# A change to a kernel

A Trainium2 kernel in Tile for eight cores. Each change is traced through the code before it is run; then its result is given, and at the end why.

## The inputs

From the reference program:

~~~python
kernel_name = 'mk_adaln_d1_jaxref_r4_85f897'
~~~

The reference program's inputs, by name, type and shape, before any split over the cores:

~~~text
L0_attn_x: bfloat16 [1, 2048, 1024]
L0_attn_Wq: bfloat16 [1024, 1024]
L0_attn_Wk: bfloat16 [1024, 256]
L0_attn_Wv: bfloat16 [1024, 256]
L0_attn_Wo: bfloat16 [1024, 1024]
L0_ffn_route_w: bfloat16 [8, 1024]
L0_ffn_A: bfloat16 [8, 16, 1024]
L0_ffn_Bw: bfloat16 [8, 1024, 16]
L0_c: bfloat16 [1, 1024]
L0_wmod: bfloat16 [1024, 6144]
~~~

## The kernel

This version passes the check below.

~~~python
from contextlib import ExitStack
import numpy as np
import concourse.bass as bass
from concourse import mybir
F32 = mybir.dt.float32
BF = mybir.dt.bfloat16
FP16 = mybir.dt.float16
U32 = mybir.dt.uint32
ACT = mybir.ActivationFunctionType
ALU = mybir.AluOpType
AX = mybir.AxisListType
ET = mybir.EngineType
PSUM = bass.MemoryType.PSUM
GROUPS = [list(range(8))]
MESH = ("core_a", "core_b", "hbm")
SCALE = 1.0 / float(np.sqrt(32.0))
STAND = 3.3 / (0.7978845608 * 32.0)
NC = 8
CT = 256
TK = 32
def input_shard_spec():
    return {
        "L0_attn_Wq": (None, MESH),
        "L0_attn_Wk": (None, MESH),
        "L0_attn_Wv": (None, MESH),
    }
def _tables():
    import ml_dtypes
    bf = ml_dtypes.bfloat16
    inv = (1.0 / 500000.0 ** (np.arange(0, 32, 2, dtype=np.float32) / 32)).astype(np.float32)
    fr = np.outer(np.arange(2048, dtype=np.float32), inv).astype(np.float32)
    c, s = np.cos(fr), np.sin(fr)
    cc = np.concatenate([c, c], 1).reshape(16, 128, 32).transpose(1, 0, 2)
    ss = np.concatenate([s, s], 1).reshape(16, 128, 32).transpose(1, 0, 2)
    rope = np.stack([cc, ss], 2).reshape(128, 16 * 2 * 32).astype(np.float16)
    eye = np.eye(128, dtype=np.float32)
    i = np.arange(128)
    pm = 0.25 * np.concatenate([i[:, None] // 4 == i[None, :] // 4, i[:, None] % 32 == i[None, :] % 32], 1)
    pm = np.ascontiguousarray(pm).astype(np.float32)
    iota = np.tile(np.arange(8, dtype=np.float32), (128, 1))
    f32c = np.ascontiguousarray(np.concatenate([eye, iota], 1)).astype(np.float32)
    qm = np.where(i[None, :] > i[:, None], -1e30, 0.0)
    dm = np.zeros((128, 4, 128), np.float32)
    for j in range(2):
        for t in range(64):
            dm[64 * j + t, 0, t] = 1.0
            dm[64 * j + t, 1, 64 + t] = 1.0
            dm[64 * j + t, 2, :t] = -1e30
            dm[64 * j + t, 3, :64 + t] = -1e30
    bfc = np.concatenate([dm.reshape(128, 512), eye, qm], 1).astype(bf)
    return dict(rope=rope, pm=pm, f32c=f32c, bfc=bfc, eyeh=eye.astype(np.float16))
def kernel(tc, ins, outs):
    nc = tc.nc
    tb = {k: nc.inline_tensor(v, name="k_" + k) for k, v in _tables().items()}
    with ExitStack() as st:
        _body(tc, nc, ins, outs[0], tb, st)
def _after(tc, inst, dep):
    tc.add_manual_dep(inst.ins, dep.ins.name, mybir.DependencyInfo(
        mybir.DependencyClass.Sync, mybir.DependencyReason.DATA), reason="order")
def _body(tc, nc, ins, out, tb, st):
    x = ins["L0_attn_x"]
    cst = st.enter_context(tc.sbuf_pool(name="cst", bufs=1))
    big = st.enter_context(tc.sbuf_pool(name="big", bufs=1))
    wk = st.enter_context(tc.sbuf_pool(name="wk", bufs=3))
    ppool = st.enter_context(tc.sbuf_pool(name="pp", bufs=6))
    ps_s = st.enter_context(tc.tile_pool(name="ps_s", bufs=2, space=PSUM))
    ps_v = st.enter_context(tc.tile_pool(name="ps_v", bufs=1, space=PSUM))
    ps_m = st.enter_context(tc.tile_pool(name="ps_m", bufs=2, space=PSUM))
    def mm(shape, dt, name):
        return ps_m.tile(shape, dt, tag="mm", name=name)
    hold = [0]
    def take():
        while hold[0] >= 99:
            yield -1
        hold[0] += 1
    def free():
        hold[0] -= 1
    startup = ExitStack()
    startup.enter_context(tc.manual_schedule(engines={ET.PE, ET.Activation, ET.DVE, ET.Pool, ET.SP}))
    nc.scalar.preload_act_table_set("natural_log_exp_and_others")
    pid = nc.sync.partition_id()
    cb_ = cst.tile([128, 8], BF, name="c_in")
    nc.scalar.dma_start(out=cb_[:], in_=ins["L0_c"][0, :].rearrange("(p k) -> p k", k=8))
    pmt = cst.tile([128, 2, 128], F32, name="pmt")
    nc.scalar.dma_start(out=pmt[:].rearrange("p a b -> p (a b)"), in_=tb["pm"][:, :])
    idh = cst.tile([128, 128], FP16, name="idh")
    nc.scalar.dma_start(out=idh[:], in_=tb["eyeh"][:, :])
    wm = big.tile([128, 6, 8, 128], BF, name="wm")
    wmv = ins["L0_wmod"].rearrange("(p k) (m c) -> p k m c", k=8, m=6)
    def load_wm(m):
        return nc.sync.dma_start(out=wm[:, m], in_=wmv[:, :, m, bass.ds(pid * 128, 128)])
    xo = big.tile([128, NC, 256], BF, name="xo")
    xv = x[0].rearrange("(c s) (h d) -> h s c d", c=NC, h=4)
    xa = big.tile([128, NC, 256], BF, name="xa")
    xav = x[0].rearrange("(c r t) (h f) -> r (t h) c f", c=NC, r=8, h=4)
    def load_xa(a, b):
        return nc.sync.dma_start(out=xa[:, a:b, :], in_=xav[bass.ds(pid, 1), :, a:b, :].rearrange("o p c f -> (o p) c f"))
    load_xa(0, 1)
    load_wm(1)
    load_wm(0)
    wqkv = big.tile([128, 8, 192], BF, name="wqkv")
    nc.sync.dma_start(out=wqkv[:, :, 0:128], in_=ins["L0_attn_Wq"].rearrange("(k p) n -> p k n", p=128))
    nc.sync.dma_start(out=wqkv[:, :, 128:160], in_=ins["L0_attn_Wk"].rearrange("(k p) n -> p k n", p=128))
    nc.sync.dma_start(out=wqkv[:, :, 160:192], in_=ins["L0_attn_Wv"].rearrange("(k p) n -> p k n", p=128))
    rope = cst.tile([128, 16, 2, 32], FP16, name="rope")
    nc.sync.dma_start(out=rope[:].rearrange("p t a d -> p (t a d)"), in_=tb["rope"][:, :])
    fc = cst.tile([128, 136], F32, name="fc")
    bfc = cst.tile([128, 768], BF, name="bfc")
    nc.sync.dma_start(out=bfc[:], in_=tb["bfc"][:, :])
    def late0(dep):
        _after(tc, load_xa(1, 4), dep)
        _after(tc, nc.sync.dma_start(out=fc[:], in_=tb["f32c"][:, :]), dep)
        _after(tc, load_xa(4, 8), dep)
    eyef, iota8 = fc[:, 0:128], fc[:, 128:136]
    dm = bfc[:, 0:512].rearrange("p (a b) -> p a b", a=4)
    idb, qmask = bfc[:, 512:640], bfc[:, 640:768]
    wo = big.tile([128, 8, 1024], BF, name="wo")
    an = big.tile([128, 1024], BF, name="an")
    rn = big.tile([8, 1024], BF, name="rn")
    bwn = big.tile([128, 8, 8, 16], BF, name="bwn")
    def late1(dep):
        for m in (2, 4, 3, 5):
            _after(tc, load_wm(m), dep)
        _after(tc, nc.sync.dma_start(out=an[:], in_=ins["L0_ffn_A"].rearrange("e r d -> (e r) d")), dep)
        _after(tc, nc.sync.dma_start(out=rn[:], in_=ins["L0_ffn_route_w"][:, :]), dep)
    def late2(dep):
        for h in range(4):
            _after(tc, nc.sync.dma_start(out=xo[32 * h:32 * h + 32, :, :], in_=xv[h, bass.ds(pid * TK, TK), :, :]), dep)
        wov = ins["L0_attn_Wo"].rearrange("(k p) n -> p k n", p=128)
        bwv = ins["L0_ffn_Bw"].rearrange("e (j p) r -> p e j r", p=128)
        for k in range(8):
            _after(tc, nc.sync.dma_start(out=bwn[:, k], in_=bwv[:, k]), dep)
        for k in range(8):
            _after(tc, nc.sync.dma_start(out=wo[:, k], in_=wov[:, k]), dep)
    q4s = [big.tile([128, 2, 4, 64], FP16, name=f"q4_{c}") for c in range(NC)]
    k4s = [big.tile([128, 2, 2, 64], FP16, name=f"k4_{c}") for c in range(NC)]
    V = big.tile([128, 16, 33], BF, name="V")
    ones = cst.tile([128, 128], F32, name="ones")
    onesh = cst.tile([128, 128], FP16, name="onesh")
    half = cst.tile([128, 2], F32, name="half")
    Lst = cst.tile([128, NC, 8], F32, name="Lst")
    nc.gpsimd.memset(half[:, 0:1], -0.5)
    nc.gpsimd.memset(half[:, 1:2], 0.5)
    nc.gpsimd.memset(onesh[:], 0.0)
    nc.gpsimd.memset(onesh[0:1, :], 1.0)
    wb = cst.tile([128, 192], FP16, name="wb")
    nc.gpsimd.memset(wb[:], 0.0)
    ab = cst.tile([128, 144], FP16, name="ab")
    nc.gpsimd.memset(ab[:], 0.0)
    nc.gpsimd.memset(V[:, :, 32:33], 1.0)
    nc.gpsimd.memset(ones[:], 1.0)
    def init_qk(c):
        nc.gpsimd.memset(q4s[c][:, :, :, 32:64], 0.0)
        nc.gpsimd.memset(k4s[c][:, :, :, 32:33], 1.0)
        nc.gpsimd.memset(k4s[c][:, :, :, 33:64], 0.0)
    kT = big.tile([128, 2048], FP16, name="kT")
    for c in range(NC):
        init_qk(c)
    scs = cst.tile([128, 8, 3], BF, name="scs")
    def silu_c():
        cf = cst.tile([128, 8], F32, name="cf")
        nc.vector.tensor_copy(cf[:], cb_[:])
        ce = cst.tile([128, 8], F32, name="ce")
        nc.scalar.activation(ce[:], cf[:], ACT.Exp, scale=-1.0)
        yield
        nc.vector.tensor_scalar(ce[:], ce[:], 1.0, None, op0=ALU.add)
        nc.vector.reciprocal(ce[:], ce[:])
        nc.vector.tensor_tensor(cf[:], cf[:], ce[:], op=ALU.mult)
        res = cst.tile([128, 8], F32, name="res")
        nc.vector.tensor_copy(scs[:, :, 0], cf[:])
        nc.vector.tensor_tensor(res[:], cf[:], scs[:, :, 0], op=ALU.subtract)
        yield
        nc.vector.tensor_copy(scs[:, :, 1], res[:])
        nc.vector.tensor_tensor(res[:], res[:], scs[:, :, 1], op=ALU.subtract)
        nc.vector.tensor_copy(scs[:, :, 2], res[:])
        yield
    def mods(ms, tag, out_m):
        n = len(ms)
        pm = mm([128, n, 3], F32, "pm" + tag)
        for i, m in enumerate(ms):
            for k in range(8):
                nc.tensor.matmul(pm[:, i, :], lhsT=wm[:, m, k, :], rhs=scs[:, k, :],
                                 start=(k == 0), stop=(k == 7))
        if tag == "a":
            yield
        mod1 = cst.tile([128, n], F32, name="mod1" + tag)
        red = nc.vector.tensor_reduce(mod1[:], pm[:], axis=AX.X, op=ALU.add)
        if tag == "a":
            late0(red)
        mod = cst.tile([128, 8, n], F32, name="mod" + tag)
        with tc.collective(replica_groups=GROUPS, shared_outs=[mod[:]], sems=1, stream="m" + tag) as cc:
            (recv,) = cc.sems
            inc = cc.remote_dma_broadcast_einops(mod[:], mod1[:], remote_sem=recv, repeat="R p f -> S p R f")
            cc.wait_inc(recv, inc, acquire=[mod[:]])
        out_m.update({m: mod[:, :, i] for i, m in enumerate(ms)})
        yield 0
    def ln_stats(srcs, tag, w):
        n = len(srcs)
        st6 = wk.tile([128, n, 6], F32, tag="st6" + tag, name="st6" + tag)
        mv = wk.tile([128, 2, n], F32, tag="mv" + tag, name="mv" + tag)
        for i, src in enumerate(srcs):
            nc.vector.bn_stats(st6[:, i, :], src)
            nc.vector.bn_aggr(mv[:, :, i], st6[:, i, :])
        return mv
    def ln_mean(mv, tag, w):
        n = mv.shape[2]
        pl = mm([128, 2, n], F32, "pl")
        nc.tensor.matmul(pl[:].rearrange("p a n -> p (a n)"), lhsT=pmt[:, w, :], rhs=mv[:].rearrange("p a n -> p (a n)"),
                         start=True, stop=True)
        ms = wk.tile([128, 2, n], F32, tag="ms" + tag, name="ms" + tag)
        nc.vector.tensor_copy(ms[:], pl[:])
        d = wk.tile([128, n], F32, tag="d" + tag, name="d" + tag)
        nc.vector.tensor_tensor(d[:], mv[:, 0, :], ms[:, 0, :], op=ALU.subtract)
        nc.vector.tensor_tensor(d[:], d[:], d[:], op=ALU.mult)
        return ms, d
    def ln_rstd(ms, d, tag, w):
        n = d.shape[1]
        pl2 = mm([128, n], F32, "pl2")
        nc.tensor.matmul(pl2[:], lhsT=pmt[:, w, :], rhs=d[:], start=True, stop=True)
        rs = wk.tile([128, n], F32, tag="rs" + tag, name="rs" + tag)
        nc.vector.scalar_tensor_tensor(rs[:], pl2[:], 1e-5, ms[:, 1, :], op0=ALU.add, op1=ALU.add)
        nc.gpsimd.tensor_tensor(rs[:], rs[:], half[:, 0:1].to_broadcast([128, n]), op=ALU.pow)
        return rs
    def xhat(src, ms, rs, i, tag, eng=None):
        xh = wk.tile([128, 256], FP16, tag="xh" + tag, name="xh" + tag, bufs=8 if tag == "1" else 2)
        (eng or nc.vector).tensor_scalar(xh[:], src, ms[:, 0, i:i + 1], rs[:, i:i + 1], op0=ALU.subtract, op1=ALU.mult)
        return xh
    def xh_transposed(xh, dst, order, act=False):
        pt = mm([128, 2, 128], FP16, "pth")
        for k in range(2):
            nc.tensor.transpose(pt[:, k, :], xh[:, k * 128:(k + 1) * 128], idh[:])
        (nc.scalar.copy if act else nc.vector.tensor_copy)(dst.rearrange("p (h k) t -> p k h t", h=4),
                              pt[:].rearrange("p k (%s) -> p k h t" % order, h=4))
    gathered = set()
    hTg = [big.tile([128, 8, 8, TK], FP16, name=f"hTg{c}") for c in range(NC)]
    hown = [big.tile([128, 8, TK], FP16, name=f"hown{c}") for c in range(NC)]
    def send_h(c):
        g = hTg[c]
        with tc.collective(replica_groups=GROUPS, shared_outs=[g[:]], sems=1, stream=f"h{c % 2}") as cc:
            (recv,) = cc.sems
            inc = cc.remote_dma_broadcast_einops(g[:], hown[c][:], remote_sem=recv, repeat="R p k t -> S p k R t")
            cc.wait_inc(recv, inc, acquire=[g[:]])
        gathered.add(c)
    def ln1(cs, send=True):
        n = len(cs)
        t = "n%d" % n
        st6 = wk.tile([128, n, 6], F32, tag="st6" + t, name="st6" + t)
        mv = wk.tile([128, 2, n], F32, tag="mv" + t, name="mv" + t)
        for i, c in enumerate(cs):
            nc.vector.bn_stats(st6[:, i, :], xa[:, c, :])
            nc.vector.bn_aggr(mv[:, :, i], st6[:, i, :])
            yield 1
        ms, d = ln_mean(mv, t, 0)
        yield 2
        rs = ln_rstd(ms, d, t, 0)
        yield 2
        if cs[0] == 4:
            nb = wk.tile([128, n], F32, tag="nb", name="nb")
            nc.vector.scalar_tensor_tensor(nb[:], ms[:, 0, :], -1.0, rs[:], op0=ALU.mult, op1=ALU.mult)
            xhs = []
            for i, c in enumerate(cs):
                xh = wk.tile([128, 256], FP16, tag="xh1", name="xh1", bufs=8)
                nc.scalar.activation(xh[:], xa[:, c, :], ACT.Identity, scale=rs[:, i:i + 1], bias=nb[:, i:i + 1])
                xhs.append(xh)
                yield 1
        else:
            xhs = [xhat(xa[:, c, :], ms, rs, i, "1") for i, c in enumerate(cs)]
        yield 2
        for i, c in enumerate(cs):
            xh_transposed(xhs[i], hown[c][:], "t h", cs[0] == 4)
            if send:
                send_h(c)
            yield 1
    P = {}
    M2 = {}
    def prep_post():
        def gate(raw, name):
            sg = cst.tile([128, 8], F32, name=name + "_s")
            nc.vector.tensor_scalar(sg[:], raw, 0.0, 2.0, op0=ALU.is_ge, op1=ALU.mult)
            mg = cst.tile([128, 8], F32, name=name + "_m")
            nc.vector.tensor_scalar(mg[:], raw, -1.0, None, op0=ALU.mult)
            nc.vector.tensor_tensor(mg[:], mg[:], raw, op=ALU.max)
            nc.vector.tensor_scalar(mg[:], mg[:], 0.25, None, op0=ALU.max)
            nc.vector.tensor_scalar(sg[:], sg[:], -1.0, None, op0=ALU.add)
            nc.vector.tensor_tensor(mg[:], mg[:], sg[:], op=ALU.mult)
            return mg
        arr = big.tile([128, 8, 136], BF, name="arr")
        pa = mm([128, 8, 128], BF, "pa")
        for k in range(8):
            nc.tensor.transpose(pa[:, k, :], an[:, k * 128:(k + 1) * 128], idb)
        nc.scalar.copy(arr[:, :, 0:128], pa[:])
        yield 1
        pr = mm([128, 8, 8], BF, "pr")
        for k in range(8):
            nc.tensor.transpose(pr[:, k, :], rn[:, k * 128:(k + 1) * 128], idb[0:8, 0:8])
        nc.vector.tensor_copy(arr[:, :, 128:136], pr[:])
        yield 2
        ga = gate(M2[2], "ga")
        gab = big.tile([128, 256], F32, name="gab")
        yield from take()
        pg = mm([128, 256], F32, "pg")
        for h in range(4):
            dg = wk.tile([128, 2, 128], F32, tag="dg", name="dg")
            for k in range(2):
                nc.scalar.activation(dg[:, k, :], eyef, ACT.Copy, scale=ga[:, h * 2 + k:h * 2 + k + 1])
            yield 2
            nc.tensor.matmul(pg[32 * h:32 * h + 32, :], lhsT=ones[:, 0:32], rhs=dg[:].rearrange("p a b -> p (a b)"),
                             start=True, stop=True, tile_position=(0, 32 * h), skip_group_check=True)
        nc.vector.tensor_copy(gab[:], pg[:])
        free()
        yield 1
        cb1 = cst.tile([128, 8], F32, name="cb1")
        nc.vector.tensor_scalar(cb1[:], M2[4], 1.0, None, op0=ALU.add)
        sbh = cst.tile([128, 8], FP16, name="sbh")
        nc.vector.tensor_copy(sbh[:], M2[3])
        ar = big.tile([128, 8, 144], FP16, name="ar")
        rf = wk.tile([128, 8, 8], F32, tag="rf", name="rf")
        nc.vector.tensor_tensor(rf[:], arr[:, :, 128:136], cb1[:].unsqueeze(2).to_broadcast([128, 8, 8]), op=ALU.mult)
        nc.vector.tensor_copy(ar[:, :, 128:136], rf[:])
        nc.vector.tensor_tensor(ar[:, :, 136:144], rf[:], ar[:, :, 128:136], op=ALU.subtract)
        for k in range(8):
            if k % 2:
                nc.scalar.activation(ar[:, k, 0:128], arr[:, k, 0:128], ACT.Copy, scale=cb1[:, k:k + 1])
            else:
                nc.vector.tensor_scalar(ar[:, k, 0:128], arr[:, k, 0:128], cb1[:, k:k + 1], None, op0=ALU.mult)
            if k % 2 == 1:
                yield 1
        yield 1
        pb_ = mm([1, 136], F32, "pbias")
        for k in range(8):
            nc.tensor.matmul(pb_[:], lhsT=sbh[:, k:k + 1], rhs=arr[:, k, :], start=(k == 0), stop=(k == 7))
        abf = cst.tile([1, 136], F32, name="abf")
        nc.vector.tensor_copy(abf[:], pb_[:])
        nc.vector.tensor_copy(ab[0:1, 0:136], abf[:])
        nc.vector.tensor_tensor(ab[0:1, 136:144], abf[:, 128:136], ab[0:1, 128:136], op=ALU.subtract)
        yield 1
        gb = gate(M2[5], "gb")
        bwr = big.tile([128, 8, 8, 16], BF, name="bwr")
        for j in range(8):
            nc.vector.tensor_scalar(bwr[:, j], bwn[:, :, j, :], gb[:, j:j + 1], None, op0=ALU.mult)
            if j % 2 == 1:
                yield 1
        yield 2
        pb = mm([128, 8, 128], BF, "pb")
        for j in range(8):
            nc.tensor.transpose(pb[:, j, :], bwr[:, j].rearrange("p e r -> p (e r)"), idb)
        bwg = big.tile([128, 1024], BF, name="bwg")
        nc.vector.tensor_copy(bwg[:], pb[:].rearrange("p a b -> p (a b)"))
        P.update(gab=gab, ar=ar, ab=ab, bwg=bwg)
        yield 1
    qT = big.tile([128, 2, 2048], FP16, name="qT")
    wf = big.tile([128, 8, 192], FP16, name="wf")
    kap = cst.tile([128, 1], F32, name="kap")
    def fold_wqkv(M):
        ca1 = cst.tile([128, 8], F32, name="ca1")
        nc.vector.tensor_scalar(ca1[:], M[1], 1.0, None, op0=ALU.add)
        sah = cst.tile([128, 8], FP16, name="sah")
        nc.vector.tensor_copy(sah[:], M[0])
        stand_scale()
        for k in (5, 7, 6, 4, 3, 2, 1, 0):
            if k % 3 == 2:
                nc.scalar.activation(wf[:, k, :], wqkv[:, k, :], ACT.Copy, scale=ca1[:, k:k + 1])
            else:
                nc.vector.tensor_scalar(wf[:, k, :], wqkv[:, k, :], ca1[:, k:k + 1], None, op0=ALU.mult)
        yield
        pb = mm([1, 192], F32, "pbq")
        for k in range(8):
            nc.tensor.matmul(pb[:], lhsT=sah[:, k:k + 1], rhs=wqkv[:, k, :], start=(k == 0), stop=(k == 7))
        nc.vector.tensor_copy(wb[0:1, :], pb[:])
    def stand_scale():
        sq = cst.tile([128, 8, 32], F32, name="sq")
        s1 = cst.tile([128, 1], F32, name="s1")
        nc.scalar.activation(sq[:], wqkv[:, :, 128:160], ACT.Square, accum_out=s1[:])
        pk = mm([128, 1], F32, "pkap")
        nc.tensor.matmul(pk[:], lhsT=ones[:], rhs=s1[:], start=True, stop=True)
        nc.vector.tensor_copy(kap[:], pk[:])
        nc.gpsimd.tensor_tensor(kap[:], kap[:], half[:, 1:2], op=ALU.pow)
        nc.gpsimd.tensor_scalar(kap[:], kap[:], -STAND, None, op0=ALU.mult)
    def exact_block0():
        q4, k4 = q4s[0], k4s[0]
        pt = mm([128, 3, 128], FP16, "pt0")
        for p in range(2):
            nc.tensor.transpose(pt[:, p, :], q4[:, 0, 2 * p:2 * p + 2, :].rearrange("p h d -> p (h d)"), idh[:])
        nc.tensor.transpose(pt[:, 2, :], k4[:, 0].rearrange("p j d -> p (j d)"), idh[:])
        qk0 = wk.tile([128, 3, 128], FP16, tag="qk0", name="qk0")
        nc.vector.tensor_copy(qk0[:], pt[:])
        yield 1
        mx = wk.tile([128, 2, 2], F32, tag="mx", name="mx")
        s0t = ps_s.tile([128, 2, 2, CT], F32, tag="s", name="s00")
        pdd = [s0t[:, j, :, 0:128] for j in range(2)]
        for j in range(2):
            nc.tensor.matmul(pdd[j], lhsT=idb, rhs=qmask.unsqueeze(1).to_broadcast([128, 2, 128]),
                             start=True, stop=False, skip_group_check=True)
        for p in range(2):
            for j in range(2):
                nc.tensor.matmul(pdd[j][:, p, :], lhsT=qk0[64 * j:64 * j + 32, p, :],
                                 rhs=qk0[64 * j:64 * j + 32, 2, :], start=False, stop=True,
                                 tile_position=(64 * j, 0), skip_group_check=True)
        yield 1
        for j in range(2):
            nc.vector.tensor_reduce(mx[:, :, j], pdd[j], axis=AX.X, op=ALU.max)
        nc.vector.tensor_scalar(q4[:, 0, :, 32], mx[:].rearrange("p a j -> p (a j)"), -1.0, None, op0=ALU.mult)
    first_mm = {}
    def qkv(c):
        q4, k4 = q4s[c], k4s[c]
        yield from take()
        ps = mm([128, 2, 192], F32, "qkv")
        def rope_of(b0, n):
            bs = slice(b0, b0 + n)
            t0 = c * 2 + b0
            A = wk.tile([128, 2, 5, 32], FP16, tag="rA", name="rA")
            B = wk.tile([128, 2, 5, 32], FP16, tag="rB", name="rB")
            src = ps[:, bs, 0:160].rearrange("p b (h d) -> p b h d", d=32)
            nc.vector.tensor_tensor(A[:, bs], src, rope[:, t0:t0 + n, 0, :].unsqueeze(2).to_broadcast([128, n, 5, 32]), op=ALU.mult)
            nc.vector.tensor_tensor(B[:, bs], src, rope[:, t0:t0 + n, 1, :].unsqueeze(2).to_broadcast([128, n, 5, 32]), op=ALU.mult)
            nc.vector.tensor_tensor(q4[:, bs, :, 0:16], A[:, bs, 0:4, 0:16], B[:, bs, 0:4, 16:32], op=ALU.subtract)
            nc.vector.tensor_tensor(q4[:, bs, :, 16:32], A[:, bs, 0:4, 16:32], B[:, bs, 0:4, 0:16], op=ALU.add)
            def kb(t, lo):
                return t[:, bs, 4:5, lo:lo + 16].to_broadcast([128, n, 2, 16])
            nc.vector.tensor_tensor(k4[:, bs, :, 0:16], kb(A, 0), kb(B, 16), op=ALU.subtract)
            nc.vector.tensor_tensor(k4[:, bs, :, 16:32], kb(A, 16), kb(B, 0), op=ALU.add)
            (nc.scalar.copy if c < 4 else nc.vector.tensor_copy)(V[:, t0:t0 + n, 0:32], ps[:, bs, 160:192])
        def stand_of(b0, n):
            l1 = wk.tile([128, 2, 4], F32, tag="l1", name="l1")
            nc.vector.tensor_reduce(l1[:, b0:b0 + n], q4[:, b0:b0 + n, :, 0:32], axis=AX.X, op=ALU.add,
                                    apply_absolute_value=True)
            nc.vector.tensor_scalar(q4[:, b0:b0 + n, :, 32], l1[:, b0:b0 + n], kap[:, 0:1], None, op0=ALU.mult)
        for b in range(2):
            for k in range(8):
                i = nc.tensor.matmul(ps[:, b, :],
                                     lhsT=hTg[c][:, k, 4 * b:4 * b + 4, :].rearrange("p r t -> p (r t)"),
                                     rhs=wf[:, k, :], start=(k == 0), stop=False)
                if c not in first_mm:
                    first_mm[c] = i
                if c == 0 and k % 2 == 1 and k < 7:
                    yield 1
            nc.tensor.matmul(ps[:, b, :], lhsT=onesh[:], rhs=wb[:], start=False, stop=True)
            if c == 0:
                rope_of(b, 1)
                if b == 1:
                    stand_of(1, 1)
                    free()
                    yield 2
                    yield from exact_block0()
                    hold[0] += 1
            elif b == 1:
                rope_of(0, 2)
                stand_of(0, 2)
            if b == 1:
                free()
            if c == 0 or b == 1:
                yield 1
        yield 4
        pq = mm([128, 3, 256], FP16, "pq")
        for b in range(2):
            for p in range(2):
                nc.tensor.transpose(pq[:, p, b * 128:(b + 1) * 128],
                                    q4[:, b, 2 * p:2 * p + 2, :].rearrange("p h d -> p (h d)"), idh[:])
            nc.tensor.transpose(pq[:, 2, b * 128:(b + 1) * 128], k4[:, b].rearrange("p j d -> p (j d)"), idh[:])
        nc.vector.tensor_copy(kT[:, c * CT:(c + 1) * CT], pq[:, 2, :])
        (nc.scalar.copy if c < 4 else nc.vector.tensor_copy)(qT[:, :, c * CT:(c + 1) * CT], pq[:, 0:2, :])
        yield 1
    ctx = {}
    cgs = {}
    def emit_S(stp):
        c, kb = stp["k"]
        off = max(0, kb - 2 * c) * 128
        s = ps_s.tile([128, 2, 2, CT], F32, tag="s", name="s")
        diag = kb >= 2 * c
        if diag:
            for t in range(2):
                for j in range(2):
                    r = slice(64 * j, 64 * j + 64)
                    nc.tensor.matmul(s[:, j, :, off:off + 128], lhsT=dm[r, t, :],
                                     rhs=dm[r, 2 + t, :].unsqueeze(1).to_broadcast([64, 2, 128]),
                                     start=(t == 0), stop=False, tile_position=(64 * j, 0), skip_group_check=True)
        for j in range(2):
            nc.tensor.matmul(s[:, j, :, off:], lhsT=kT[64 * j:64 * j + 33, kb * 128:(kb + 1) * 128],
                             rhs=qT[64 * j:64 * j + 33, :, c * CT + off:(c + 1) * CT],
                             start=not diag, stop=True, tile_position=(64 * j, 0), skip_group_check=True)
        Pt = ppool.tile([128, 2, 2, CT], BF, tag="P", name="P")
        nc.scalar.activation(Pt[:, :, :, off:], s[:, :, :, off:], ACT.Exp, scale=SCALE)
        stp["P"] = Pt
    def emit_PV(stp):
        c, kb = stp["k"]
        if kb == 0:
            ctx[c] = [ps_v.tile([128, 2, 2, 2, 33], F32, tag=f"pv{t}", name=f"pv{t}") for t in range(2)]
        pvs = ctx[c]
        Pt = stp["P"]
        for j in range(2):
            for p in range(2):
                for b in range(max(0, kb - 2 * c), 2):
                    for t in range(2):
                        r = slice(64 * t, 64 * t + 64)
                        nc.tensor.matmul(pvs[t][:, j, p, b, :], lhsT=Pt[r, j, p, b * 128:(b + 1) * 128], rhs=V[r, kb, :],
                                         start=(kb == 0 and j == 0 and b == 0 and p == 0), stop=(kb == 2 * c + b),
                                         tile_position=(64 * t, 0), skip_group_check=True)
        if kb < 2 * c + 1:
            return
        pa = wk.tile([128, 2, 2, 2, 33], F32, tag="pva", name="pva")
        nc.vector.tensor_copy(pa[:], pvs[0][:])
        pv = wk.tile([128, 2, 2, 2, 33], F32, tag="pvs", name="pvs")
        nc.vector.tensor_tensor(pv[:], pvs[1][:], pa[:], op=ALU.add)
        ctxn = wk.tile([128, 2, 2, 2, 32], BF, tag="ctxn", name="ctxn")
        L = Lst[:, c, :].rearrange("p (j q b) -> p j q b", j=2, q=2)
        nc.gpsimd.tensor_copy(L, pv[:, :, :, :, 32])
        rc = wk.tile([128, 2, 2, 2], F32, tag="rc", name="rc")
        nc.vector.reciprocal(rc[:], pv[:, :, :, :, 32])
        for j in range(2):
            nc.vector.tensor_tensor(ctxn[:, :, :, j, :].rearrange("t b p d -> t p b d"), pv[:, j, :, :, 0:32],
                                    rc[:, j].unsqueeze(3).to_broadcast([128, 2, 2, 32]), op=ALU.mult)
        ctx[c] = ctxn
    def send_ctx(c):
        ctxn = ctx[c]
        pc = mm([128, CT], BF, "pc")
        for b in range(2):
            nc.tensor.transpose(pc[:, b * 128:(b + 1) * 128], ctxn[:, b].rearrange("p a b d -> p (a b d)"), idb)
        ctxT = wk.tile([128, 8, TK], BF, tag="ctxT", name="ctxT")
        nc.vector.tensor_copy(ctxT[:].rearrange("p s t -> p (s t)"), pc[:])
        cg = big.tile([128, 8, TK], BF, name=f"cg{c}")
        with tc.collective(replica_groups=GROUPS, shared_outs=[cg[:]], sems=1, stream=f"a{c % 2}") as cc:
            (recv,) = cc.sems
            inc = cc.remote_dma_broadcast_einops(cg[:], ctxT[:], remote_sem=recv, rearrange="R p S t -> S p R t")
            cc.wait_inc(recv, inc, acquire=[cg[:]])
        cgs[c] = cg
    def post(c):
        cg = cgs[c]
        gab, ar, ab, bwg = P["gab"], P["ar"], P["ab"], P["bwg"]
        yield from take()
        w = mm([128, 256], F32, "w")
        for r in range(8):
            for n in range(4):
                nc.tensor.matmul(w[32 * n:32 * n + 32, :], lhsT=cg[:, r, :], rhs=wo[:, r, n * 256:(n + 1) * 256],
                                 start=(r == 0), stop=(r == 7), tile_position=(0, 32 * n), skip_group_check=True)
        x1 = wk.tile([128, 256], F32, tag="x1", name="x1")
        nc.vector.tensor_tensor(x1[:], w[:], gab[:], op=ALU.mult)
        free()
        (nc.vector if c == NC - 1 else nc.gpsimd).tensor_tensor(x1[:], x1[:], xo[:, c, :], op=ALU.add)
        mv = ln_stats([x1[:]], "2", 1)
        yield 3
        ms, d = ln_mean(mv, "2", 1)
        yield 2
        rs = ln_rstd(ms, d, "2", 1)
        xh = xhat(x1[:], ms, rs, 0, "2")
        yield 3
        h2 = wk.tile([128, 8, TK], FP16, tag="h2", name="h2")
        xh_transposed(xh, h2[:], "h t")
        yield 2
        pr = mm([TK, 144], F32, "pr2")
        for k in range(8):
            nc.tensor.matmul(pr[:], lhsT=h2[:, k, :], rhs=ar[:, k, :], start=(k == 0), stop=False)
        nc.tensor.matmul(pr[:], lhsT=onesh[:, 0:TK], rhs=ab[:], start=False, stop=True)
        lg = wk.tile([TK, 16], F32, tag="lg", name="lg")
        nc.vector.tensor_copy(lg[:, 8:16], pr[:, 136:144])
        nc.vector.tensor_tensor(lg[:, 0:8], pr[:, 128:136], lg[:, 8:16], op=ALU.add)
        m8 = wk.tile([TK, 8], F32, tag="m8", name="m8")
        nc.vector.max(m8[:], lg[:, 0:8])
        i8 = wk.tile([TK, 8], U32, tag="i8", name="i8")
        nc.vector.max_index(i8[:], m8[:], lg[:, 0:8])
        ix = wk.tile([TK, 1], F32, tag="ix", name="ix")
        nc.vector.tensor_copy(ix[:], i8[:, 0:1])
        rw = wk.tile([TK, 8], F32, tag="rw", name="rw")
        nc.vector.tensor_scalar(rw[:], iota8[0:TK], ix[:, 0:1], m8[:, 0:1], op0=ALU.is_equal, op1=ALU.mult)
        wh = wk.tile([TK, 8, 16], BF, tag="wh", name="wh")
        nc.vector.tensor_tensor(wh[:], pr[:, 0:128].rearrange("p (e r) -> p e r", r=16),
                                rw[:].unsqueeze(2).to_broadcast([TK, 8, 16]), op=ALU.mult)
        yield 4
        pw = mm([128, TK], BF, "pw")
        nc.tensor.transpose(pw[:], wh[:].rearrange("p e r -> p (e r)"), idb[0:TK, 0:TK])
        whT = wk.tile([128, TK], BF, tag="whT", name="whT")
        nc.vector.tensor_copy(whT[:], pw[:])
        yield 2
        po = mm([128, 256], F32, "po")
        for n in range(4):
            nc.tensor.matmul(po[32 * n:32 * n + 32, :], lhsT=whT[:], rhs=bwg[:, n * 256:(n + 1) * 256],
                             start=True, stop=True, tile_position=(0, 32 * n), skip_group_check=True)
        x2 = wk.tile([128, 256], BF, tag="x2", name="x2")
        nc.vector.tensor_tensor(x2[:], po[:], x1[:], op=ALU.add)
        og = big.tile([128, 8, 256], BF, name=f"og{c % 4}", tag=f"og{c % 4}")
        with tc.collective(replica_groups=GROUPS, shared_outs=[og[:]], sems=1, stream=f"o{c % 2}") as cc:
            (recv,) = cc.sems
            inc = cc.remote_dma_broadcast_einops(og[:], x2[:], remote_sem=recv, repeat="R p f -> S p R f")
            cc.wait_inc(recv, inc, acquire=[og[:]])
        for h in range(4):
            eng = nc.scalar if (c == NC - 1 and h % 2) else nc.sync
            eng.dma_start(out=out[0, c * CT:(c + 1) * CT, h * 256:(h + 1) * 256].rearrange("(r t) d -> t r d", t=TK),
                          in_=og[32 * h:32 * h + 32])
        yield 1
    def run(*gens):
        for g in gens:
            for _ in g:
                pass
    l0 = ln1([0], send=False)
    l1 = ln1([1, 2, 3], send=False)
    sc = silu_c()
    M1 = {}
    mg = mods((0, 1), "a", M1)
    next(l0)
    next(sc)
    next(l0)
    next(sc)
    next(l0)
    next(sc)
    next(l0)
    next(mg)
    next(mg)
    run(l0)
    send_h(0)
    run(fold_wqkv(M1))
    junk = ps_v.tile([128, 512], F32, tag="pv0", name="junk")
    for _ in range(4):
        nc.tensor.matmul(junk[:, 0:384], lhsT=idh[:], rhs=wqkv[:, 0:2, :].rearrange("p a b -> p (a b)"),
                         start=True, stop=True)
    next(l1)
    next(l1)
    next(l1)
    q0 = qkv(0)
    for n in range(40):
        if next(q0, None) is None:
            break
        if n in (3, 5, 7, 8, 9, 10):
            next(l1)
        if n in (8, 9, 10):
            send_h(n - 7)
    run(l1)
    startup.close()
    tc.no_sync_barrier()
    steps = [dict(k=(c, kb)) for c in range(NC) for kb in range(2 * c + 2)]
    tasks = [("l4", lambda: ln1([4, 5, 6, 7])), ("q1", lambda: qkv(1)), ("mb", lambda: mods((2, 4, 3, 5), "b", M2)),
             ("q2", lambda: qkv(2)), ("q3", lambda: qkv(3)), ("q4", lambda: qkv(4)), ("pp", prep_post),
             ("q5", lambda: qkv(5)), ("p0", lambda: post(0)),
             ("p1", lambda: post(1)), ("q6", lambda: qkv(6)), ("p2", lambda: post(2)), ("p3", lambda: post(3)),
             ("q7", lambda: qkv(7)), ("p4", lambda: post(4)), ("p5", lambda: post(5)), ("p6", lambda: post(6))]
    sent = {}
    done = {"q0"}
    active = []
    LA = 2
    pe = [0.0]
    mm0 = nc.tensor.matmul
    def startable(name, i):
        if name[0] == "q":
            return int(name[1:]) in gathered
        if name[0] == "p" and name != "pp":
            return "pp" in done and sent.get(int(name[1:]), 10 ** 6) + 4 <= i
        return True
    def cost():
        return 0
    def advance(a, i):
        try:
            d = next(a[1])
            a[2] = i + abs(d)
            return d
        except StopIteration:
            active.remove(a)
            done.add(a[0])
    def fill(i, budget):
        n = 0
        while n < budget:
            k = 0
            while k < len(tasks) and len(active) < 3:
                if startable(tasks[k][0], i):
                    nm, f = tasks.pop(k)
                    active.append([nm, f(), i])
                else:
                    k += 1
                    if k > 2:
                        break
            a = next((a for a in active if a[2] <= i), None)
            if a is None:
                return
            if advance(a, i) != -1:
                n += 1
    def force(name):
        if name[0] == "q" and int(name[1:]) not in gathered:
            force("l1" if int(name[1:]) < 4 else "l4")
        while name not in done:
            a = next((a for a in active if a[0] == name), None)
            if a is None:
                k = next(k for k, t in enumerate(tasks) if t[0] == name)
                nm, f = tasks.pop(k)
                a = [nm, f(), 0]
                active.append(a)
            blocked = advance(a, 0) == -1
            for o in list(active):
                if o is not a and (blocked or o[0] == "l4"):
                    advance(o, 0)
    late1(first_mm[0])
    fill(0, 1)
    emitted = 0
    for i, s in enumerate(steps):
        c = s["k"][0]
        while emitted < min(len(steps), i + 1 + LA):
            force("q%d" % steps[emitted]["k"][0])
            if steps[emitted]["k"] == (2, 0):
                late2(first_mm[2])
            emit_S(steps[emitted])
            emitted += 1
        look = 3 if c < 2 else 7
        force("q%d" % steps[min(i + look, len(steps) - 1)]["k"][0])
        fill(i, 2)
        emit_PV(s)
        if i + 1 == len(steps) or steps[i + 1]["k"][0] != c:
            send_ctx(c)
            sent[c] = i
    active.insert(0, ["p7", post(NC - 1), 0])
    i = len(steps) + 4
    while active or tasks:
        fill(i, 1)
        for a in list(active):
            if advance(a, i) == -1:
                continue
        i += 1
~~~

## The check

Each version is built for the chip and then run in the instruction-level simulator with its race detector on. The run must end, and the outputs must be finite and agree with the reference within bounds. A version can fail by a data race, a semaphore race, a deadlock, NaN or inf, wrong values, a read of memory that it has not written, or a refusal by the build. The simulator fills memory that was never written with NaN and refuses most reads of bytes that still belong to an earlier tile. Tile gives a tile its slot at its first write; tiles of one tag take their slots in the order in which the code first writes them, while other ready work may be reordered; a deadlock over slots is found when the kernel is built.

## Change 1, to the kernel above

~~~diff
--- before.py
+++ after.py
@@ -70,7 +70,7 @@
         return ps_m.tile(shape, dt, tag="mm", name=name)
     hold = [0]
     def take():
-        while hold[0] >= 99:
+        while hold[0] >= 1:
             yield -1
         hold[0] += 1
     def free():
@@ -625,6 +625,7 @@
     run(l1)
     startup.close()
     tc.no_sync_barrier()
+    st.enter_context(tc.manual_schedule(engines={ET.PE, ET.Activation, ET.DVE, ET.Pool, ET.SP}))
     steps = [dict(k=(c, kb)) for c in range(NC) for kb in range(2 * c + 2)]
     tasks = [("l4", lambda: ln1([4, 5, 6, 7])), ("q1", lambda: qkv(1)), ("mb", lambda: mods((2, 4, 3, 5), "b", M2)),
              ("q2", lambda: qkv(2)), ("q3", lambda: qkv(3)), ("q4", lambda: qkv(4)), ("pp", prep_post),
~~~

### Trace

1. The diff.
 - Hunk 1: `while hold[0] >= 99` becomes `>= 1`. It touches no buffer directly; it shifts when `qkv`, `prep_post` and `post` get past `take()`, and so the order in which code is emitted.
 - Hunk 2: a second `manual_schedule` over PE, Activation, DVE, Pool and SP, kept by `st` until the end. It touches every tag of the steady part, among them `mm` (2), `s` (2), `pv0`/`pv1` (1), `P` (6), and the `wk` tags (3, but `xh2` 2).

2. Can `take()` spin forever? Only `prep_post` keeps a hold across yields (`pg`, four `yield 2`). `qkv(c>=1)` and `post` reach `free()` without a yield. q0 balances to 0: take, free, `hold[0] += 1`, free. A -1 sets `a[2] = i + 1`, so `fill` moves on, and `force` advances the others when blocked. Closed.

3. `mm` in written order: `pg` keeps one slot; every other `mm` tile is read by code emitted before the next yield. At most two are live, so the tag closes. `s` is read by the Exp right behind it; three P tiles are live of 6.

4. Is anything read before its load is written down? `bwn` is loaded by `late2`, emitted when step 6, (2,0), is emitted at i=4. `prep_post` starts at i=4 and reads `bwn` much later. Closed.

5. With engines kept in written order, a tile waiting for a slot stalls its whole engine. Does any `wk` tag have more live tiles than slots? `xhat` uses `bufs=8 if tag == "1" else 2`, so `xh2` has two. Each `post` writes xh on DVE, does `yield 3`, then reads it in PE transposes. `fill` permits three active posts, so timing decides.

6. The trips by hand. i=0: force q1 pulls l4 along, then mb finishes. i=3: q2 is forced and pp enters. i=6: q3 is forced and q4 enters. i=7: pp takes the hold. q5 gets -1 from i=9 and q6 from i=13. i=15: pp frees, and q5 runs. pp's remaining yields fall at 16–22, then 23, 24, 25, 26 and 28; it ends at i=29.

7. i=29: p0, p1 and p2 start together. First parts: p0 at 29, p1 and p2 at 30. xh is written by p0 at 34, p1 and p2 at 35; p0's transposes come at 37. p2's xh stalls DVE until then. Does PE need DVE in between? Steps 35–37 are inside c=5 (30–41): only S, Exp and PV, all on PE and ACT. p0's `pt` slot comes from a `pl2` whose reader precedes the stalled xh. PE reaches the transposes, so this burst clears.

8. Next burst. p0 ends at 46 and p3 enters; p1 ends at 47 and q7 enters; p2 ends at 48 and p4 enters, with p3's first part at 48. At i=49 `force("q7")` (step 56 is c=7) finishes q7, and p5 enters since `sent[5]` = 41 and 45 <= 49. p4 and p5 do first parts at 49. Means: p3 at 51, p4 and p5 at 52. xh: p3 at 53, p4 and p5 at 54. p3's transposes: i=56.

9. At i=54 p3's and p4's xh fill both slots; p5's xh is the third. DVE waits for p3's transposes of i=56. What does PE meet first? Step 55 ends c=6 (42–55). There `emit_PV` emits `nc.vector.tensor_copy(pa[:], pvs[0][:])`, the add, the reciprocal and the ctxn multiplies, all on DVE behind p5's xh. `send_ctx(6)` then emits `nc.tensor.transpose(pc[...], ctxn...)` on PE, ahead of p3's transposes.

10. The cycle: p5's xh (DVE) waits for a slot; the slot waits for p3's transposes (PE); those stand behind the `pc` transposes; those need ctxn (DVE), behind p5's xh. p4's xh is released later still, at 57. The second `manual_schedule` makes PE and DVE issue in written order, so neither engine steps around. Before the change other ready work could be reordered past the waiting xh.

11. Remaining places: x1 has three live of 3. At the end only p6 and p7 overlap. The collectives are emitted in the same order on all cores and add no cycle of their own.

12. Ranking: the `xh2` cycle is fixed by written order, independent of timing, and is a slot deadlock that the build finds before any data is compared. The forecast is a deadlock. The remaining doubt is a slip in the hand count of the trips.

Verdict before the run: it deadlocks (chance of passing: 12 in 100).

### Result

The version deadlocked.

~~~text
concourse.bass_interp.DeadlockException: Deadlock detected!
Tile xh2_2723 (needed by I-2724, InstTensorScalarPtr from kernel.py::226) is waiting for a slot of tag 'xh2' (without tag= or offset=, a tile's tag is its name) of pool 'wk' (bufs=2); all of that tag's slots are held by xh2_2688, xh2_2716.
If the tiles on a line above must be live at the same time, raise bufs= for their tag or give some of them another tag.
Core 0, ins I-2755, InstTensorCopy from kernel.py::501 deadlocked waiting for instruction I-2724, InstTensorScalarPtr from kernel.py::226 to start in instruction I-2755
Core 0, ins I-2757, InstTensorTensor from kernel.py::503 deadlocked waiting for instruction I-2755, InstTensorCopy from kernel.py::501 to complete in instruction I-2757
Core 0, ins I-2759, InstTensorCopy from kernel.py::506 deadlocked waiting for instruction I-2757, InstTensorTensor from kernel.py::503 to complete in instruction I-2759
Core 0, ins I-2761, InstReciprocal from kernel.py::508 deadlocked waiting for instruction I-2757, InstTensorTensor from kernel.py::503 to complete in instruction I-2761
Core 0, ins I-2762, InstTensorTensor from kernel.py::510 deadlocked waiting for instruction I-2761, InstReciprocal from kernel.py::508 to complete in instruction I-2762
Core 0, ins I-2762, InstTensorTensor from kernel.py::510 deadlocked waiting for instruction I-2757, InstTensorTensor from kernel.py::503 to complete in instruction I-2762
Core 0, ins I-2763, InstTensorTensor from kernel.py::510 deadlocked waiting for instruction I-2761, InstReciprocal from kernel.py::508 to complete in instruction I-2763
Core 0, ins I-2763, InstTensorTensor from kernel.py::510 deadlocked waiting for instruction I-2757, InstTensorTensor from kernel.py::503 to complete in instruction I-2763
Core 0, ins I-2763, InstTensorTensor from kernel.py::510 deadlocked waiting for instruction I-2762, InstTensorTensor from kernel.py::510 to start in instruction I-2763
Core 0, ins I-2765, InstMatmult from kernels/tile
~~~

## Trying a fix

Steps 9 and 10 found it: xh2_2724's slot request is tile xh2_2723, written by I-2724; xh2_2688 and xh2_2716 hold both slots, and I-2755, the copy into `pa`, stands behind it. The message is cut at "kernels/tile". Three active posts need three slots.

~~~diff
--- before.py
+++ after.py
@@ -223,5 +223,5 @@
         return rs
     def xhat(src, ms, rs, i, tag, eng=None):
-        xh = wk.tile([128, 256], FP16, tag="xh" + tag, name="xh" + tag, bufs=8 if tag == "1" else 2)
+        xh = wk.tile([128, 256], FP16, tag="xh" + tag, name="xh" + tag, bufs=8 if tag == "1" else 3)
         (eng or nc.vector).tensor_scalar(xh[:], src, ms[:, 0, i:i + 1], rs[:, i:i + 1], op0=ALU.subtract, op1=ALU.mult)
         return xh
~~~

At most three posts are active, so each xh2 gets a slot before its transposes are written down. The other post tags already have 3, P has 6 with three live, and every mm reader but that of pg precedes the next yield. The third slot adds 512 bytes per partition to roughly 196,000, under the usable 208 KiB. What could remain is a fourth live x1 near p7, or a collective ordering that the first deadlock hid. Chance of passing: 86 in 100.

The patched version passed the check.

The run confirms that a third `xh2` slot suffices and that the pools fit; it ran in the simulator, not on a chip. The patch cures the fault for the check, keeps both hunks and gives up only SBUF space. The forecast's "every mm reader but that of pg precedes the next yield" is false for startup: `mods` yields at `if tag == "a":` before its reduce, and `qkv(0)` yields between matmuls into `ps`. Both lie before the second `manual_schedule`. Two more phrases of that try are wrong. "xh2_2724" is no tile: the waiting tile is xh2_2723 and its writer is instruction I-2724. "The other post tags already have 3" does not hold for `og0` to `og3`, which have one slot each in `big`.

## Why change 1 failed

The deciding rule comes from the code and the message: an in-order engine cannot proceed when its head waits for a slot that is freed only after work queued behind that head on the same engine. In the starting kernel the same two `xh2` slots sufficed because the steady part was not under manual order, so other ready work could pass the waiting write.

On a chip. The build stops while the instructions are being ordered, so no program exists and nothing reaches a chip.

The trace in hindsight. The forecast of a deadlock was right, and steps 8 to 10 decided it. The result settles step 12's doubt about a slip in the hand count: the third xh stalls DVE at the end of a column, as step 9 has it.

Three slips change nothing in the forecast. Step 1 gives 3 slots to every `wk` tag but `xh2`, though `xh1` has 8. Step 2 says that only `prep_post` keeps a hold across yields, but q0 also yields while it holds; it ends in the startup part with the hold at 0. Step 3 says that every `mm` tile but `pg` is read before the next yield, which the startup parts of `mods` and `qkv(0)` do not do.

The patched version passed with `take()` still at 1 and the manual order still in place, so three slots are enough for that order. Whether the manual order without the `take()` edit would deadlock too was not run.

To carry over. When a change puts engines under manual order, count for each pool tag the tiles live across yields of concurrently active generators against `bufs`. For each write that must wait, check whether the read that frees its slot stands behind work that needs the stalled engine.
